# A change to a kernel

A Trainium2 kernel in Tile. Each change is traced through the code before it is run; then its result is given, and at the end why.

## The kernel

This version passes the check below. Parts that the changes do not touch are left out, as marked.

~~~python
from contextlib import ExitStack
import concourse.bass as bass
import concourse.tile as tile
from concourse import mybir
from concourse.bass import ts
from concourse.masks import make_causal_mask, make_identity
from concourse._compat import with_exitstack
F32 = mybir.dt.float32
BF16 = mybir.dt.bfloat16
AF = mybir.ActivationFunctionType
ALU = mybir.AluOpType
AX = mybir.AxisListType
# ... lines 13 to 36 left out
):
    nc = tc.nc
    B, T, D = x.shape
    HD = W1.shape[1]
    P = 128
    hd = D // H
    scale = float(hd) ** -0.5
    TB = 512
    NTT = TB // P
    NHALF = T // TB
    NC = D // P
# ... lines 48 to 50 left out
    NQ = HD // D
    HB = D // 2
# ... lines 53 to 55 left out
    kvp = ctx.enter_context(tc.tile_pool(name="kvp", bufs=3))
# ... lines 57 to 59 left out
    rowp = ctx.enter_context(tc.tile_pool(name="rowp", bufs=1))
    tmp = ctx.enter_context(tc.tile_pool(name="tmp", bufs=2))
    small = ctx.enter_context(tc.tile_pool(name="small", bufs=2))
    kept = ctx.enter_context(tc.tile_pool(name="kept", bufs=1, space=bass.MemoryType.DRAM))
    ps_st = ctx.enter_context(tc.tile_pool(name="ps_st", bufs=1, space=PSUM))
    ps_po = ctx.enter_context(tc.tile_pool(name="ps_po", bufs=1, space=PSUM))
    ps_l = ctx.enter_context(tc.tile_pool(name="ps_l", bufs=1, space=PSUM))
    ctx.enter_context(tc.manual_schedule())
    blocks = [(b, h) for b in range(B) for h in range(NHALF)]
    NB = len(blocks)
    now = {"PE": 0.0, "DVE": 0.0, "ACT": 0.0, "POOL": 0.0}
    written, left = {}, {}
    shape = [None]
    pool_spans = []
    NEVER = float("inf")
    SYNC, PIPE, SWITCH, TABLE = 100, 250, 150, 1283
# ... lines 76 to 90 left out
        now[engine] = end
# ... lines 92 to 132 left out
    banks = [ps_l.tile([P, TB], F32, tag=f"l{i}", name=f"bank_{i}") for i in range(3)]
    live = [False] * len(banks)
    BANK = "a bank"
    def bank_at():
        free = [left.get(("l", i), 0.0) for i in range(3) if not live[i]]
        return min(free, default=NEVER)
    def lin_bank():
        i = min(
            (i for i in range(3) if not live[i]),
            key=lambda i: left.get(("l", i), 0.0),
# ... lines 143 to 145 left out
    def copy_out(dst, bank, src, writes=(), last=True):
        key = ("l", bank)
        if sooner([key], writes, 690, 585) == "DVE":
            nc.vector.tensor_copy(dst, src)
            note("DVE", 690, [key], writes)
        else:
            nc.scalar.copy(dst, src)
            note_act(585, None, [key], writes)
        live[bank] = not last
    def combine_out(out, bank, src, other, reads=(), writes=(), op=ALU.add, last=True):
        nc.vector.tensor_tensor(out, src, other, op)
# ... lines 157 to 171 stand in the diff
        r0 = (i * NC + k) * P
        return w[r0 : r0 + P, :]
    def quarter(w, i, kh, fh):
        r0, f0 = kh * HB, i * D + fh * HB
        if w is W2:
            r0, f0 = kh * (HD // 2) + i * HB, fh * HB
        return w[r0 : r0 + HB, f0 : f0 + HB].rearrange("(k p) n -> p k n", p=P)
    def mlp_steps(n):
        return [("u", n, i) for i in range(NQ)] + [("d", n, part) for part in range(4)]
    plan = {
        -1: [("mod", 1), ("turn",), ("mod", 0), ("sums", "k", 0), ("at", 0)]
        + [("load_xa", 1), ("sums", "q", 0), ("k", 0), ("norm_a", 1), ("q", 0), ("columns",)]
        + [("sums", "v", 0), ("at", 1), ("v", 0)],
# ... lines 185 to 217 stand in the diff
    def source_of(step):
        kind = step[0]
        if kind == "u":
            return W1, step[-1]
        if kind == "proj":
# ... lines 223 to 228 left out
    RAW = ((0, 0), (1, 0), (0, 1), (1, 1))
    GATES = {"a": (2, bproj), "m": (5, None)}
    def raw_step(step):
        return step[0] in ("k", "q", "v") and step[1] == 0
# ... lines 233 to 268 left out
    queue_free = [0.0]
    def fetch(upto=NEVER):
        while len(ring) < min(len(order), upto) and (len(ring) < RING or len(ring) - RING in used):
# ... lines 272 to 277 left out
            if len(at) == 4:
                nc.sync.dma_start(w.rearrange("p (k n) -> p k n", n=HB), quarter(*at))
            elif is_sum:
# ... lines 281 to 284 left out
            queue_free[0] = max(queue_free[0], now["PE"]) + 450
# ... lines 286 to 289 left out
    def piece(i):
        fetch()
        assert len(ring) > i
        return ring[i]
    def release(*indices):
        used.update(indices)
        fetch()
    def halves(i):
# ... lines 298 to 306 stand in the diff
        b, h = blocks[n]
        rows = row_tile(f"hat_{n}")
        if is_turned(f"a{n}"):
            for a in range(P // SQ):
                r0 = h * TB + a * P
                nc.sync.dma_start(
                    rows[a * SQ : (a + 1) * SQ, :, :],
                    x[b, r0 : r0 + P, :].rearrange("(t r) d -> r t d", r=SQ),
                )
        else:
            for t in range(NTT):
                nc.sync.dma_start(rows[:, t, :], x[b, h * TB + t * P : h * TB + (t + 1) * P, :])
        return [rows[:, t, :] for t in range(NTT)]
    x_pre = {0: load_x(0)}
    ada = {}
    for i in (1, 0):
        ada[i] = act.tile([P, NC, TB], F32, tag="hT", name=f"ada_{i}", bufs=NQ)
# ... lines 324 to 334 left out
    for some in row_sets:
        count = sum(n for _, n in some)
        rows = tmp.tile([P, TB], F32, tag="y", name=f"rows_{first_row}")[:count, :P]
        r0 = 0
# ... lines 339 to 367 left out
    def parameter_columns():
        rows, r0, count = row_tiles.pop(0)
        bank = lin_bank()
# ... lines 371 to 377 left out
    def modulation(i):
        at = [] if i in ada else take(4)
        part = {kf: halves(j) for kf, j in zip(RAW, at)}
# ... lines 381 to 384 left out
        bank = lin_bank()
        ps = banks[bank][:, :P]
# ... lines 387 to 421 left out
    def half(i, size):
        return slice(i * size, (i + 1) * size)
# ... lines 424 to 427 left out
    def gates(kind):
        i, bias = GATES[kind]
        at = take(4)
        part = {kf: halves(j) for kf, j in zip(RAW, at)}
# ... lines 432 to 437 left out
        bank = lin_bank()
        ps = banks[bank][:B, :]
# ... lines 440 to 455 left out
        for name, row in made:
            kept_rows[name] = kept.tile([B, D], F32, tag=f"kept_{name}", name=f"kept_{name}")
            nc.sync.dma_start(kept_rows[name], row)
    def gate_broadcasts(b, kind):
        for name in [name for name in (f"g{kind}", f"gb{kind}") if name in kept_rows]:
            row = rowp.tile([P, D], F32, tag=f"row{name}", name=f"row_{name}_{b}")
            nc.sync.dma_start(row, kept_rows[name][b : b + 1, :].to_broadcast([P, D]))
            gate_rows[name] = row
    jobs = []
    def add_job(job, reads, first=False):
        at = sum(1 for other in jobs if other[2]) if first else len(jobs)
        jobs.insert(at, (job, reads, first))
    def run_jobs(everything=False):
        while jobs and (
            everything or (now["DVE"] <= now["PE"] and due(jobs[0][1]) <= now["PE"])
        ):
# ... lines 472 to 481 stand in the diff
    def run_pool_jobs(everything=False):
        while pool_jobs and (
            everything or (now["POOL"] <= now["PE"] and due(pool_jobs[0][1]) <= now["PE"])
        ):
            pool_jobs.pop(0)[0]()
    excursions = []
    alone = [True]
    def excursion(job, reads, first=False):
        if alone[0]:
            job()
        else:
            excursions.insert(0 if first else len(excursions), (job, reads))
    def run_excursions(limit=None):
        n = len(excursions) if limit is None else min(limit, len(excursions))
        for _ in range(n):
            excursions.pop(0)[0]()
    def hurry():
        while jobs and due(jobs[0][1]) <= now["PE"] + 500:
            jobs.pop(0)[0]()
        while excursions and due(excursions[0][1]) <= now["PE"] + 500:
            excursions.pop(0)[0]()
    hats, last_rows = {}, []
    def normalize(tiles, key, sources):
# ... lines 505 to 525 left out
        def apply():
            rows = row_tile(f"xh_{key}") if key[0] == "m" else None
# ... lines 528 to 543 left out
    def normalize_tile(xt, key, t, source):
# ... lines 545 to 555 left out
        written["hat", key, t] = NEVER
# ... lines 557 to 567 left out
    def turn_first():
        st = ps_st.tile([P, HPG, TB], F32, tag="st", name="st_turned")
        for t in range(NTT):
            yield [("hat", "a0", t)], []
            for c in range(NC):
                nc.tensor.transpose(st[:, c, ts(t, P)], hats["a0"][t][:, ts(c, P)], ident)
                note_pe(TR, "whole", [("hat", "a0", t)], ["st"])
# ... lines 575 to 581 stand in the diff
            )
            note("DVE", 700, [("hat", key, t)], [])
            if t == NTT - 1:
                ready = now["DVE"] + SYNC
                for a in range(P // SQ):
                    transfers.append((ready, lambda a=a: put(a)))
                transfers.append((ready + 5000, get))
        def put(a):
            nc.sync.dma_start(
                there[:, ts(a, P)].rearrange("(k r) n -> r k n", r=SQ),
                squares[a * SQ : (a + 1) * SQ, :, :],
            )
        def get():
            nc.sync.dma_start(xm, there.rearrange("(c p) n -> p c n", p=P))
            written["spread", key] = queue_free[0] + 5000
        written["spread", key] = NEVER
        for t in range(NTT):
            add_job(lambda t=t: turn(t), [("hat", key, t)])
    def modulated(key, gain, shift, b, guards):
        for t in ("B11", "B21", "B22", "T1", "T2", "T3", "T4"):
            written[key, t] = NEVER
        rows_turned = is_turned(key)
        yield [*(("hat", key, t) for t in range(NTT)), *guards], [] if rows_turned else [BANK]
        got = hats.pop(key)
        xm = act.tile([P, NC, TB], F32, tag="xm", name=f"xm_{key}")
        sums = act.tile([P, 3, 2, HB], F32, tag="t", name=f"t_{key}")
        one, two = slice(0, 2), slice(2, 4)
        left_half, right_half = slice(0, HB), slice(HB, TB)
        part = {
            "B11": xm[:, one, left_half],
            "B21": xm[:, two, left_half],
            "B22": xm[:, two, right_half],
            "T1": xm[:, one, right_half],
            "T2": sums[:, 0, :, :],
# ... lines 616 to 621 stand in the diff
        if rows_turned:
            turn_rows(key, got, xm)
            yield [("spread", key)], []
        for c in range(NC):
            if rows_turned:
                if c:
                    yield [("spread", key)], []
                from_ps, held = xm[:, c, :], ("spread", key)
            elif turned is None:
# ... lines 631 to 633 left out
                for t in range(NTT):
                    if t:
                        yield [("hat", key, t)], []
                    nc.tensor.transpose(banks[bank][:, ts(t, P)], got[t][:, ts(c, P)], ident)
                    note_pe(TR, "whole", [("hat", key, t)], [("l", bank)])
                from_ps, held = banks[bank], ("l", bank)
# ... lines 640 to 656 left out
            if turned is None and not rows_turned:
                live[bank] = False
            if c == 1:
                nc.vector.tensor_tensor(part["T1"], part["T1"], part["B11"], ALU.subtract)
                note("DVE", 700, [at["B11"], at["T1"]], [at["T1"]], port=True)
        nc.vector.tensor_tensor(part["T2"], part["B22"], part["T1"], ALU.subtract)
        note("DVE", 700, [at["B22"], at["T1"]], [at["T2"]], port=True)
        for out, a, b in (("T3", "T2", "B11"), ("T4", "B21", "T2")):
            if turned is None:
                either(part[out], part[a], part[b], ALU.subtract, [at[a], at[b]], [at[out]])
            else:
                nc.vector.tensor_tensor(part[out], part[a], part[b], ALU.subtract)
                note("DVE", 700, [at[a], at[b]], [at[out]], port=True)
    def accumulate(pairs, reads=(), close=True):
        yield reads, [BANK]
        bank = lin_bank()
        for i, (lhsT, rhs) in enumerate(pairs):
            if i:
                yield [], []
            matmul(banks[bank], lhsT, rhs, i == 0, close and i == len(pairs) - 1, reads, bank)
        return bank
    qTs, kTs, vs = {}, {}, {}
    projected, valued = set(), set()
    xm_of, hTs, hidden = {}, {}, set()
    SUMS = (("S1", "A21", "A22", ALU.add), ("S2", "S1", "A11", ALU.subtract),
            ("S3", "A11", "A21", ALU.subtract), ("S4", "A12", "S2", ALU.subtract))
    LABEL = {id(Wqkv): "qkv", id(W1): "up", id(W2): "down", id(Wproj): "proj"}
    def keep(w, i, a, piece):
        at = kept.tile([P, D], F32, tag=f"kept_{LABEL[id(w)]}_{i}_{a}", name=f"kept_{LABEL[id(w)]}_{i}_{a}")
        kept_sums[id(w), i, a] = at
        nc.sync.dma_start(at, piece)
    def weight_sums(step, part):
        w, i = source_of(step)
        stage = act.tile([P, NC, TB], F32, tag="hT", name=f"sums_{step[0]}_{i}", bufs=NQ)
        got = {"A11": part[0, 0], "A12": part[1, 0], "A21": part[0, 1], "A22": part[1, 1]}
        for j, (out, a, b, op) in enumerate(SUMS):
            got[out] = stage[:, j, :].rearrange("p (k n) -> p k n", n=HB)
            nc.gpsimd.tensor_tensor(got[out], got[a], got[b], op)
            keys = [("sums", *step, x) for x in (a, b)]
            note("POOL", 1290, keys, [("sums", *step, out)])
            keep(w, i, out, stage[:, j, :])
        return got
    IN_PLACE = (("A22", "A21", "A22", ALU.add, "S1"), ("A21", "A11", "A21", ALU.subtract, "S3"),
                ("A11", "A22", "A11", ALU.subtract, "S2"), ("A12", "A12", "A11", ALU.subtract, "S4"))
    def preparation():
# ... lines 702 to 704 left out
            stage = act.tile([P, NC, TB], F32, tag="hT", name=f"prep_{LABEL[id(w)]}_{i}", bufs=NQ)
# ... lines 706 to 712 left out
        while loaded:
            if todo:
                load(*todo.pop(0))
            w, i, got, ready = loaded.pop(0)
# ... lines 717 to 724 left out
    def run_preparation(everything=False):
# ... lines 726 to 736 left out
    def sum_weights(step):
        at = take(4)
        part = {kf: halves(j) for kf, j in zip(RAW, at)}
# ... lines 740 to 743 left out
    def strassen(step, x, dest, target, row, done, put=None, after={}):
        name = "_".join(map(str, step))
        raw = raw_step(step)
        if raw:
            at, w = summed.pop(step)
# ... lines 749 to 753 left out
        def product(a, t, bank=None):
            start = bank is None
            reads = [(x, t)] + ([("sums", *step, a)] if raw and a[0] == "S" else [])
            for i in range(2):
                for k in range(2):
                    if i + k:
                        yield [], []
                    elif start:
                        yield reads, [BANK]
                        bank = lin_bank()
                    else:
                        yield reads, [("l", bank)]
# ... lines 766 to 774 stand in the diff
                release(at_of[a])
            if t in after:
                after[t]()
            return bank
        def blocks_of(bank):
            return banks[bank].rearrange("p (i n) -> p i n", n=HB)
        def place(f, t, bank, other=None, reads=(), last=True):
            if put is not None:
                put(f, t, bank, blocks_of(bank), other, reads, last)
            elif other is None:
# ... lines 785 to 787 left out
        def partial(kind):
            return tmp.tile([P, 2, HB], F32, tag=kind, name=f"{kind}_{name}", bufs=1)
        k1, k2, k4 = "p1", "u2", "u4"
        a = yield from product("A11", "B11")
        p1 = partial("p1")
        copy_out(p1, a, blocks_of(a), [k1], last=False)
        before = tail_key[0]
# ... lines 795 to 803 left out
        if not early:
            a = yield from product("A12", "B21", a)
            place(0, 0, a)
        c = yield from product("S1", "T1")
        u4 = partial("u4")
        combine_out(u4, c, blocks_of(c), u2, [k2], [k4], last=False)
        d = yield from product("S3", "T3")
        place(1, 1, d, u4, [k4], last=False)
        key = ("tail", *step)
        def tail():
            yield from product("S4", "B22", c)
            place(0, 1, c, u2, [k2])
            yield from product("A22", "T4", d)
            place(1, 0, d, u2, [k2])
            if raw:
                release(*at)
            written[key] = 0.0
            done()
# ... lines 822 to 830 stand in the diff
            f"a{n}",
            lambda f, t: dst[:, half(f, 2), half(t, HB)],
            (tag, n),
            False,
            done,
        )
    def project_v(step):
        n = step[1]
        yield [("free for v", n)], []
        def valued_now():
            valued.add(n)
            written["v done", n] = 0.0
        v = kvp.tile([P, NTT, D], F32, tag="v", name=f"v_{n}", bufs=2)
        vs[n] = v
        yield from strassen(
            step,
            f"a{n}",
            lambda f, t: v[:, half(t, 2), half(f, HB)],
# ... lines 849 to 852 left out
    residual, stored = {}, {}
# ... lines 854 to 859 left out
    LANDING = 10000
    def add_to(xt, other, reads, writes, op=ALU.add):
        either(xt, xt, other, op, [*reads, *writes], writes)
    def half_sums(n, t):
        att = qTs[n]
        one, two = slice(0, 2), slice(2, 4)
        left_half, right_half = slice(0, HB), slice(HB, TB)
        key = f"p{n}"
# ... lines 868 to 877 left out
        part = xm_of[key]
        if t == "T2":
            part[t] = tmp.tile([P, 2, HB], F32, tag="t2", name=f"t2_{n}", bufs=1)
# ... lines 881 to 884 left out
    def project_half(n):
# ... lines 886 to 894 left out
        def put(f, t, bank, ps, other, reads, last):
# ... lines 896 to 898 left out
            gate = gate_rows["ga"][:, c].unsqueeze(1).to_broadcast([P, 2, HB])
            if other is None:
                combine_out(y, bank, ps, gate, [("row", "ga")], [ky], ALU.mult, last=last)
            else:
                combine_out(y, bank, ps, other, reads, [ky], last=last)
                add_to(y, gate, [("row", "ga")], [ky], ALU.mult)
            add_to(residual[n][:, half(t, 2), c], y, [ky], [("xr", n, 2 * t), ("xr", n, 2 * t + 1)])
        def done():
            run_pool_jobs(True)
            normalize([residual[n][:, t, :] for t in range(NTT)], f"m{n}", [("xr", n, t) for t in range(NTT)])
            written["normal", n] = 0.0
        after = {"B11": lambda: half_sums(n, "T3"), "B21": lambda: half_sums(n, "T4")}
        yield from strassen(("proj", n), f"p{n}", None, None, True, done, put, after)
    def project_out(n):
        at = take(NC)
        yield [("attended", n)], []
        attT = qTs[n]
        tiles = [residual[n][:, t, :] for t in range(NTT)]
        for t, xt in enumerate(tiles):
            xt_job = lambda t=t, xt=xt: add_to(xt, gate_rows["gba"], [("row", "gba")], [("xr", n, t)])
# ... lines 919 to 927 stand in the diff
            if last:
                while len(begun) <= max(t, 1):
                    yield from begin(len(begun))
# ... lines 931 to 942 stand in the diff
            combine_out(y, bank, banks[bank], gate_rows["ga"], [("row", "ga")], [ky], ALU.mult)
            if last:
                run_pool_jobs(True)
                nc.vector.tensor_tensor(xt, xt, y, ALU.add)
                note("DVE", 700, [ky, ("xr", n, t)], [("xr", n, t)], port=True)
                following = normalize_tile(xt, f"m{n}", t, ("xr", n, t))
# ... lines 949 to 951 left out
            else:
                add_to(xt, y, [ky], [("xr", n, t)])
# ... lines 954 to 957 left out
        if not last:
            normalize(tiles, f"m{n}", [("xr", n, t) for t in range(NTT)])
    def up(step):
        _, n, q = step
# ... lines 962 to 975 left out
        written["g", n, q] = NEVER
        hT = act.tile([P, NC, TB], F32, tag="hT", name=f"hT_{n}_{q}", bufs=NQ)
        hTs[n, q] = hT
        yield from strassen(
            step,
            f"m{n}",
            lambda f, t: hT[:, half(f, 2), half(t, HB)],
# ... lines 983 to 987 left out
    def settle(n, f, t, y, ky):
        c = half(f, HB)
        gate = gate_rows["gm"][:, c].unsqueeze(1).to_broadcast([P, 2, HB])
        keys = [("xr", n, 2 * t), ("xr", n, 2 * t + 1)]
        add_to(y, gate, [("row", "gm")], [ky], ALU.mult)
# ... lines 993 to 1001 stand in the diff
        at = iter(take(NQ * len(DOWN_ORDER[part])))
        places = {
            "B11": (0, left_half), "B12": (0, right_half),
            "B21": (1, left_half), "B22": (1, right_half),
        }
# ... lines 1007 to 1014 left out
        def product(operand):
            kh, tokens = places[operand]
            reads = [(n, operand), ("g", n, 2 * kh), ("g", n, 2 * kh + 1)]
            bank = None
            for i in range(NQ):
                p = next(at)
                for k in range(2):
                    c = 2 * i + k
                    hT = hTs[n, 2 * kh + c // NC][:, c % NC, tokens]
                    for m in range(2):
                        if bank is None:
                            yield reads, [BANK]
                            bank = lin_bank()
# ... lines 1028 to 1034 stand in the diff
            return bank, banks[bank].rearrange("p (i n) -> p i n", n=HB)
        def last_product(u3, next_pieces):
            kh, tokens = places["B21"]
            c = half(1, HB)
            gate = gate_rows["gm"][:, c]
            xr = residual[n]
            b, h = blocks[n]
            for m in range(2):
                nc.vector.tensor_tensor(u3[:, m, :], u3[:, m, :], gate, ALU.mult)
                nc.vector.tensor_tensor(xr[:, m, c], xr[:, m, c], u3[:, m, :], ALU.add)
                note("DVE", 800, [key("u3")], [("xr", n, m)])
            for m in range(2):
                yield [(n, "B21")], [BANK]
                bank = lin_bank()
                for i in range(NQ):
                    for k in range(2):
# ... lines 1051 to 1053 left out
                        hT = hTs[n, 2 * kh + at_q // NC][:, at_q % NC, tokens]
# ... lines 1055 to 1063 left out
                r0 = h * TB + m * P
                nc.sync.dma_start(out[b, r0 : r0 + P, :], xr[:, m, :])
            release(*next_pieces)
        def stage(kind, tag, bufs=1):
# ... lines 1068 to 1071 left out
        if part == 0:
            yield [("g", n, 0), ("g", n, 1), "prepared"], []
            combine(nc.vector, "B12", "B12", "B11")
            bank, ps = yield from product("B11")
# ... lines 1076 to 1078 left out
            bank, ps = yield from product("B12")
            got["u5"] = stage("p5", "u4")
            copy_out(got["u5"], bank, ps, [key("u5")])
        elif part == 1:
            bank, ps = yield from product("B22")
# ... lines 1084 to 1088 left out
            bank, ps = yield from product("B21")
# ... lines 1090 to 1094 left out
        elif part == 2:
            bank, ps = yield from product("B22")
# ... lines 1097 to 1102 left out
        else:
            u2, u5 = got["u2"], got["u5"]
            bank, ps = yield from product("B11")
# ... lines 1106 to 1113 left out
            bank, ps = yield from product("B21")
            y = stage("y21", "y", 2)
            y_key("y21", True)
            combine_out(y, bank, ps, u3, [key("u3")], [key("y21")])
            settle(n, 1, 0, y, key("y21"))
            store(n, 0)
            for q in range(NQ):
                hTs.pop((n, q))
    def perform(step):
        kind = step[0]
        if kind == "mod":
            yield from modulation(step[1])
        elif kind == "columns":
            parameter_columns()
        elif kind == "turn":
            yield from turn_first()
        elif kind == "gates":
            yield from gates(step[1])
        elif kind == "load_xa":
            x_pre[step[1]] = load_x(step[1])
            written["x", f"a{step[1]}"] = now["PE"] + 6000
# ... lines 1135 to 1149 stand in the diff
            normalize(x_pre.pop(step[1]), key, [("x", key)] * NTT)
        elif kind == "at":
            n = step[1]
            guards = [("m used", n - 3)] if n > 2 else [("v done", 0)] if n == 2 else []
            start(modulated(f"a{n}", *columns_of["a"], blocks[n][0], guards))
        elif kind == "beside":
            start(perform(step[1]))
        elif kind == "sums":
            sum_weights(step[1:])
        elif kind == "mt":
            n = step[1]
            guards = [("v done", n + 1)]
            start(modulated(f"m{n}", *columns_of["m"], blocks[n][0], guards))
        elif kind == "k":
            yield [("free for k", step[1])], []
            yield from project_T(step, kTs, kvp, "kT", lambda: None)
        elif kind == "q":
            yield from project_T(step, qTs, act, "qT", lambda: projected.add(step[1]))
        elif kind == "v":
            yield from project_v(step)
        elif kind == "preps":
            prepared[0] = [preparation(), 0.0]
            written["prepared up"] = written["prepared"] = NEVER
        elif kind == "rows":
            gate_broadcasts(*step[1:])
        elif kind == "proj":
            n = step[1]
            written["hat", f"m{n}", 0] = NEVER
            yield from (project_out if n in plain_proj else project_half)(n)
        elif kind == "u":
            yield from up(step)
        elif kind == "d":
            yield from down(*step[1:])
    def linear(windows):
        for w in windows:
            for step in plan[w]:
                yield from perform(step)
# ... lines 1187 to 1207 left out
    def linear_wait():
        return min((wait_of(thread[1]) for thread in threads()), default=NEVER)
    def work():
        if linear_wait() == NEVER:
# ... lines 1212 to 1214 left out
        if linear_wait() == NEVER:
            run_preparation(True)
        assert linear_wait() < NEVER
        before = spent[0]
        advance(min(threads(), key=lambda thread: wait_of(thread[1])))
# ... lines 1220 to 1233 left out
    def until(condition):
        while not condition():
            work()
    def step_aside(reads, writes):
        while threads():
            if linear_wait() == NEVER:
                hurry()
            own, other = wait_of((reads, writes)), linear_wait()
# ... lines 1242 to 1247 left out
        while BANK in writes and bank_at() == NEVER:
# ... lines 1249 to 1284 left out
    units = [u for ng in groups for u in score_units(*ng)]
# ... lines 1286 to 1289 left out
    unit_at = [0]
# ... lines 1291 to 1295 left out
    def diagonals(parts, sc):
        if parts[-1][4] == parts[0][4]:
            first, span = parts[0][3] - P, len(parts) * P
# ... lines 1299 to 1316 left out
    def scores_by_heads(n, g, parts, reads):
        h = blocks[n][1]
        for some in (range(HPG - 1), range(HPG - 1, HPG)):
            step_aside(reads, [BANK])
            of = {j: lin_bank() for j in some}
            for qt, kh, c0, w, gg in parts:
                for j, bank in of.items():
                    r = slice(j * hd, (j + 1) * hd)
                    nc.tensor.matmul(
# ... lines 1326 to 1330 left out
                        skip_group_check=True,
# ... lines 1332 to 1348 left out
    def scores_at_once(n, g, parts, reads):
# ... lines 1350 to 1352 left out
        for qt, kh, c0, w, gg in parts:
            for j in range(HPG):
                r = slice(j * hd, (j + 1) * hd)
                nc.tensor.matmul(
# ... lines 1357 to 1361 left out
                    skip_group_check=True,
# ... lines 1363 to 1376 left out
    def split_maxima(n, g, h):
# ... lines 1378 to 1385 left out
        ready = due([("mx", n, g)])
# ... lines 1387 to 1392 left out
        for _ in range(4):
# ... lines 1394 to 1398 left out
    def maxima_rows():
        while rows_due:
# ... lines 1401 to 1411 left out
            row = tmp.tile([P, TB], BF16, tag="mrow", name=f"mrow_{n}_{g}")
# ... lines 1413 to 1419 left out
    def weights_T(n, g, parts):
# ... lines 1421 to 1425 left out
        for k, c0, w, gg in parts:
            row = m_rows[n, gg]
            for j in range(HPG):
                r = slice(j * hd, (j + 1) * hd)
                nc.tensor.matmul(
# ... lines 1431 to 1435 left out
                    skip_group_check=True,
                )
        for k, c0, w, gg in parts:
            kT = keys_of(n, k // NTT)
            for j in range(HPG):
                r = slice(j * hd, (j + 1) * hd)
                nc.tensor.matmul(
# ... lines 1443 to 1447 left out
                    skip_group_check=True,
# ... lines 1449 to 1470 left out
    def weigh(n, g, parts, pT, slot, last):
# ... lines 1472 to 1477 left out
        for k, c0, w, _ in parts:
            v = vs[n - h + k // NTT]
            for j in range(HPG):
                r = slice(j * hd, (j + 1) * hd)
                nc.tensor.matmul(
# ... lines 1483 to 1487 left out
                    skip_group_check=True,
# ... lines 1489 to 1495 left out
        bank = lin_bank()
# ... lines 1497 to 1543 left out
    def add_weights(n, g, parts, pT, slot):
# ... lines 1545 to 1547 left out
        acc, first = totals[n, g]
        for _, c0, w, _ in parts:
# ... lines 1550 to 1558 left out
    def attend():
        previous = None
        for n in range(NB):
            h = blocks[n][1]
            slots = []
            mine = sum(exp_need(parts) for g in range(NC) for parts in weight_units(n, g))
            for g in range(NC):
                nxt = groups.index((n, g)) + 1
                n_slots = len(weight_units(n, g))
                over = n_slots - 1 if g % 2 == 0 else n_slots
                for k in range(n_slots):
                    upto = len(units)
# ... lines 1571 to 1573 left out
                        if (n, g) == (0, NC - 1) and k < n_slots - 1:
                            upto = lo + k
                        if k == n_slots - 1 and nxt + 1 < len(groups):
                            upto += max(1, len(score_units(*groups[nxt + 1])) // n_slots)
                    slots.append((g, k, n_slots, upto))
            mine += sum(score_need(*unit) for unit in units[unit_at[0] : slots[-1][3]])
# ... lines 1580 to 1585 stand in the diff
                parts = weight_units(n, g)[k]
                while rows_due and any((n, part[3]) not in m_rows for part in parts):
                    maxima_rows()
                pT, slot = weights_T(n, g, parts)
                run_excursions(1)
                pace(exp_need(parts))
# ... lines 1592 to 1594 left out
                for i in (n, n + 1) if h == 0 else (n,):
                    written["free for v", i] = 0.0
                if k > 0:
                    add_weights(n, g, [part for part in parts if part[3] == g], pT, slot)
# ... lines 1599 to 1603 left out
                while unit_at[0] < upto:
# ... lines 1605 to 1612 left out
    def close(n, g, parts, pT, slot, last):
        until(lambda: n - blocks[n][1] + parts[-1][0] // NTT in valued)
        own, other = [[part for part in parts if (part[3] == g) == of] for of in (True, False)]
        weigh(n, g, own, pT, slot, last)
        if other:
            shared[n, g + 1] = other, pT, slot
        elif parts[0][0] > 0 and (n, g) != first_end:
            free_p.append(slot)
        if parts[0][0] == 0:
            totals[n, g] = (pT, slot)
            if (n, g) in shared:
                more, pT, slot = shared.pop((n, g))
                weigh(n, g, more, pT, slot, False)
                add_weights(n, g, more, pT, slot)
                if (n, g) != first_end:
                    free_p.append(slot)
        if last:
            finish(n, g)
    def next_scores():
        until(lambda: units[unit_at[0]][0] in projected)
        scores(*units[unit_at[0]])
        unit_at[0] += 1
    def pace(ns):
        stream["due"] += ns * stream["rate"]
    def exp_need(parts):
        used = parts[-1][1] + parts[-1][2]
        return 600 + 900 * used / TB
    def score_need(n, g, parts):
        ns = 300 + sum(100 + 2100 * w / TB for _, _, _, w, _ in parts)
        return ns + (150 + 550 * len(parts) if parts[0][1] == blocks[n][1] else 0)
# ... lines 1643 to 1648 stand in the diff
        if n > 1:
            written["free for v", n] = NEVER
        if n > 2:
            written["free for k", n] = NEVER
    for t in range(NTT):
        written["att", NB - 1, t] = NEVER
    ident_b = const.tile([P, P], BF16, tag="ident_b", name="ident_b")
    nc.vector.tensor_copy(ident_b, ident)
    normalize(x_pre.pop(0), "a0", [("x", "a0")] * NTT)
    run_jobs(True)
    open_main([-1], 1.0)
    b2_rows = const.tile([P, 2, HB], F32, tag="b2_rows", name="b2_rows")
    nc.scalar.dma_start(b2_rows.rearrange("p a n -> p (a n)"), b2.unsqueeze(0).to_broadcast([P, D]))
    nc.gpsimd.tensor_tensor(b2_rows[:, 1, :], b2_rows[:, 1, :], b2_rows[:, 0, :], ALU.subtract)
    until(lambda: 0 in projected)
    for _ in range(len(TRIANGLE)):
# ... lines 1665 to 1713 left out
    for i, (shape, dtype) in enumerate(_OUTS):
# ... lines 1715 to 1721 left out
~~~

## The check

Each version is built for the chip and then run in the instruction-level simulator with its race detector on. The run must end, and the outputs must be finite and agree with the reference within bounds. A version can fail by a data race, a semaphore race, a deadlock, NaN or inf, wrong values, a read of memory that it has not written, or a refusal by the build. The simulator fills memory that was never written with NaN and refuses most reads of bytes that still belong to an earlier tile. Tile gives a tile its slot at its first write; tiles of one tag take their slots in the order in which the code first writes them, while other ready work may be reordered; a deadlock over slots is found when the kernel is built.

## Change 1, to the kernel above

~~~diff
--- before.py
+++ after.py
@@ -157,15 +157,28 @@
         note("DVE", 690, [("l", bank), *reads], writes)
         live[bank] = not last
     def matmul(ps, lhsT, rhs, start, stop, reads=(), bank=None):
+        if len(rhs.shape) == 3:
+            ps = ps.rearrange("p (a n) -> p a n", a=rhs.shape[1])
         for j in range(HPG):
             r = slice(j * hd, (j + 1) * hd)
+            columns = lhsT[:, j, :] if len(lhsT.shape) == 3 else lhsT[:, r]
             nc.tensor.matmul(
-                ps[r, :], lhsT[:, r], rhs, start=start, stop=stop, skip_group_check=True
+                ps[r], columns, rhs, start=start, stop=stop, skip_group_check=True
             )
         n = 1
         for d in rhs.shape[1:]:
             n *= d
         note_pe(2 * COLUMN * n, "columns", reads, [] if bank is None else [("l", bank)])
+    SQ = 32
+    def token_tile(columns, i, n):
+        if is_turned(f"m{n}"):
+            return columns.rearrange("p (a t r) -> p t a r", t=2, r=SQ)[:, i]
+        return columns[:, ts(i, P)]
+    def row_tiles_of(rows, n):
+        if is_turned(f"m{n}"):
+            tiles = rows.rearrange("(h a t r) d -> h t a r d", h=2, t=2, r=SQ)
+            return [tiles[i // 2, i % 2] for i in range(NTT)]
+        return [rows[ts(i, P), :] for i in range(NTT)]
     MM = 853
     TR = 108
     def rows_of(w, i, k):
@@ -185,33 +198,36 @@
         0: [("load_xa", 2), ("preps",), ("k", 1), ("norm_a", 2), ("gates", "a"), ("q", 1)]
         + [("mod", 4), ("at", 2), ("v", 1), ("mod", 3), ("gates", "m")],
     }
-    late = []
+    late, downs = [], []
     for w in range(1, NB):
         n = w - 1
         m = mlp_steps(n)
         even = blocks[n][1] == 0
         rows_a = [("rows", blocks[n][0], "a")] if even else []
         rows_m = [("rows", blocks[n][0], "m")] if even else []
-        own = m[:1] + ([("load_xa", w + 2)] if w + 2 < NB else []) + m[1:3]
-        own += [("norm_a", w + 2)] if w + 2 < NB else []
+        at = [("at", w + 2)] if w + 2 < NB else []
+        ups = m[:1] + ([("load_xa", w + 2)] if w + 2 < NB else []) + m[1:3]
+        ups += ([("norm_a", w + 2)] if w + 2 < NB else []) + m[3:4] + at
+        head = rows_a + [("load_xr", n)]
+        if w == 1:
+            steps = head + [("k", w + 1), ("proj", n), ("mt", n), ("q", w + 1)]
+        elif w == 2:
+            steps = downs[2:] + [("v", w)] + head + [("proj", n), ("mt", n), ("q", w + 1), ("k", w + 1)]
+        elif w < NB - 1:
+            steps = late + head + [("v", w), ("proj", n), ("mt", n)] + downs + [("q", w + 1), ("k", w + 1)]
+        else:
+            steps = late + head + [("v", w), ("proj", n), ("mt", n)] + downs
+        cut = m[2] if blocks[w][1] == 0 else None
+        i = ups.index(cut) if cut in ups else len(ups)
+        plan[w] = steps + rows_m + ups[:i]
+        late, downs = ups[i:], m[4:]
+        if w == 1:
+            plan[w] += downs[:2]
         if w == NB - 1:
-            steps = late[:1] + [("load_xr", n)] + rows_a + [("proj", n), ("mt", n)] + late[1:]
-            steps += [("v", w)] + rows_m + own + m[3:6]
-            late = m[6:]
-        else:
-            steps = late + [("v", w), ("load_xr", n)] + rows_a + [("proj", n), ("k", w + 1)]
-            if w == 1:
-                steps = [("load_xr", n)] + rows_a + [("k", w + 1), ("proj", n)]
-            steps += [("mt", n), ("q", w + 1)] + rows_m + own
-            at = [("at", w + 2)] if w + 2 < NB else []
-            if blocks[w][1] == 0:
-                late = m[3:4] + at + m[4:]
-            else:
-                steps += m[3:4] + at + m[4:6]
-                late = m[6:]
-        plan[w] = steps
+            plan[w] += late + downs[:2]
+            downs = downs[2:]
     n = NB - 1
-    plan[NB] = [("load_xr", n), late[0], ("beside", ("proj", n)), late[1], ("mt", n)] + mlp_steps(n)
+    plan[NB] = [("load_xr", n), downs[0], ("beside", ("proj", n)), downs[1], ("mt", n)] + mlp_steps(n)
     plain_proj = (NB - 2, NB - 1)
     kept_sums = {}
     column_source = {"k": (Wqkv, 1), "q": (Wqkv, 0), "v": (Wqkv, 2)}
@@ -298,9 +314,9 @@
         return piece(i).rearrange("p (k n) -> p k n", n=HB)
     cond_sb = tmp.tile([P, TB], F32, tag="y", name="cond_sb")[:B, :]
     nc.sync.dma_start(cond_sb, cond)
-    SQ = 32
     def is_turned(key):
-        return key[0] == "a" and int(key[1:]) >= 4
+        n = int(key[1:])
+        return n >= 4 if key[0] == "a" else 4 <= n < NB - 1
     def row_tile(name):
         return tmp.tile([P, NTT, D], F32, tag="hat", name=name, bufs=1)
     def load_x(n):
@@ -472,10 +488,11 @@
             jobs.pop(0)[0]()
     transfers = []
     def run_transfers(everything=False):
-        while transfers and (
-            everything or max(queue_free[0], transfers[0][0]) <= now["PE"]
-        ):
-            ready, transfer = transfers.pop(0)
+        while transfers:
+            i = min(range(len(transfers)), key=lambda i: transfers[i][0])
+            if not everything and max(queue_free[0], transfers[i][0]) > now["PE"]:
+                return
+            ready, transfer = transfers.pop(i)
             queue_free[0] = max(queue_free[0], now["PE"], ready) + 700
             transfer()
     pool_jobs = []
@@ -575,7 +592,7 @@
         first_turned.append(st)
     def turn_rows(key, tiles, xm):
         squares = xm.rearrange("p c (j r) -> p (c j) r", r=P)
-        there = kept.tile([D, TB], F32, tag=f"turned_{int(key[1:]) % 2}", name=f"turned_{key}")
+        there = kept.tile([D, TB], F32, tag=f"turned_{key[0]}{int(key[1:]) % 2}", name=f"turned_{key}")
         def turn(t):
             nc.vector.transpose(
                 squares[:, :, ts(t, SQ)], tiles[t].rearrange("p (k r) -> p k r", r=SQ)
@@ -616,6 +633,12 @@
             "T3": sums[:, 1, :, :],
             "T4": sums[:, 2, :, :],
         }
+        if rows_turned and key[0] == "m":
+            tokens = xm.rearrange("p c (a h n) -> p c h a n", h=2, n=2 * SQ)
+            part["B11"], part["T1"] = tokens[:, one, 0], tokens[:, one, 1]
+            part["B21"], part["B22"] = tokens[:, two, 0], tokens[:, two, 1]
+            for i, t in enumerate(("T2", "T3", "T4")):
+                part[t] = sums[:, i, :, :].rearrange("p c (a n) -> p c a n", n=2 * SQ)
         xm_of[key] = part
         at = {t: (key, t) for t in part}
         turned = first_turned.pop() if key == "a0" else None
@@ -766,9 +789,13 @@
                     if a in at_of and a not in w:
                         w[a] = halves(at_of[a])
                     first, second = w[a][:, k, :], xm_of[x][t][:, k, :]
-                    lhsT, rhs = (second, first) if row else (first, second)
+                    if x[0] == "p":
+                        lhsT, rhs = token_tile(second, i, int(x[1:])), first
+                    else:
+                        lhsT, rhs = (second, first) if row else (first, second)
+                        lhsT = lhsT[:, ts(i, P)]
                     matmul(
-                        banks[bank][:, ts(i, HB)], lhsT[:, ts(i, P)], rhs,
+                        banks[bank][:, ts(i, HB)], lhsT, rhs,
                         start and i + k == 0, k == 1, reads, bank,
                     )
             if a in at_of:
@@ -822,9 +849,14 @@
         written[key] = NEVER
         tail_key[0] = key
         start(tail())
+    def key_tag(n):
+        return "odd_kT" if n % 2 else f"even_kT_{n // 2 % 2}"
     def project_T(step, store, pool, tag, done):
         n = step[1]
-        dst = pool.tile([P, NC, TB], F32, tag=tag, name=f"{tag}_{n}")
+        if tag == "kT":
+            dst = pool.tile([P, NC, TB], F32, tag=key_tag(n), name=f"{tag}_{n}", bufs=1)
+        else:
+            dst = pool.tile([P, NC, TB], F32, tag=tag, name=f"{tag}_{n}")
         store[n] = dst
         yield from strassen(
             step,
@@ -919,9 +951,11 @@
             pool_jobs.append((xt_job, [("xr", n, t)]))
         last = n == NB - 1
         begun = []
+        def tokens(c, t):
+            return token_tile(attT[:, c, half(t // 2, HB)], t % 2, n)
         def begin(t):
             bank = yield from accumulate(
-                [(attT[:, c, ts(t, P)], piece(at[c])) for c in range(NC - 1)], [("att", n)], False
+                [(tokens(c, t), piece(at[c])) for c in range(NC - 1)], [("att", n)], False
             )
             begun.append(bank)
         for t, xt in enumerate(tiles):
@@ -931,12 +965,12 @@
                 bank = begun[t]
                 yield [("att", n, t)], []
                 matmul(
-                    banks[bank], attT[:, NC - 1, ts(t, P)], piece(at[NC - 1]), False, True,
+                    banks[bank], tokens(NC - 1, t), piece(at[NC - 1]), False, True,
                     [("att", n, t)], bank,
                 )
             else:
                 bank = yield from accumulate(
-                    [(attT[:, c, ts(t, P)], piece(at[c])) for c in range(NC)], [("att", n)]
+                    [(tokens(c, t), piece(at[c])) for c in range(NC)], [("att", n)]
                 )
             y = tmp.tile([P, D], F32, tag="y", name=f"y_{n}_{t}", bufs=2)
             ky = y_key("proj", True)
@@ -993,9 +1027,9 @@
         add_to(residual[n][:, half(t, 2), c], y, [ky], keys)
     def store(n, t):
         b, h = blocks[n]
+        rows = row_tiles_of(out[b, h * TB : (h + 1) * TB, :], n)
         for i in (2 * t, 2 * t + 1):
-            r0 = h * TB + i * P
-            nc.sync.dma_start(out[b, r0 : r0 + P, :], residual[n][:, i, :])
+            nc.sync.dma_start(rows[i], residual[n][:, i, :])
         stored[n + 1] = max(stored.get(n + 1, 0.0), due([("xr", n, 2 * t), ("xr", n, 2 * t + 1)]))
     def down(n, part):
         left_half, right_half = slice(0, HB), slice(HB, TB)
@@ -1028,7 +1062,7 @@
                         else:
                             yield [], []
                         matmul(
-                            banks[bank][:, ts(m, HB)], hT[:, ts(m, P)], halves(p)[:, k, :],
+                            banks[bank][:, ts(m, HB)], token_tile(hT, m, n), halves(p)[:, k, :],
                             c + m == 0, c == 2 * NQ - 1, reads, bank,
                         )
                 release(p)
@@ -1135,15 +1169,16 @@
         elif kind == "load_xr":
             n = step[1]
             b, h = blocks[n]
-            if n == NB - 2:
-                xr = kvp.tile([P, NTT, D], F32, tag="kT", name=f"xr_{n}")
+            if n % 2:
+                yield [("free for xr", n)], []
+                spare = key_tag(min(n + 3, NB))
+                xr = kvp.tile([P, NTT, D], F32, tag=spare, name=f"xr_{n}", bufs=1)
             else:
                 xr = xrp.tile([P, NTT, D], F32, tag="xr", name=f"xr_{n}")
             residual[n] = xr
-            for t in range(NTT):
-                r0 = h * TB + t * P
-                nc.sync.dma_start(xr[:, t, :], x[b, r0 : r0 + P, :])
-                landed = max(now["PE"], stored.get(n, 0.0)) + LANDING + 700 * t
+            for t, rows in enumerate(row_tiles_of(x[b, h * TB : (h + 1) * TB, :], n)):
+                nc.sync.dma_start(xr[:, t, :], rows)
+                landed = max(now["PE"], stored.get(n - 1, 0.0)) + LANDING + 700 * t
                 written["xr", n, t] = landed
         elif kind == "norm_a":
             key = f"a{step[1]}"
@@ -1580,6 +1615,7 @@
             stream["rate"] = planned_time(n) / mine * (0.7 if n == 0 else 1.0)
             written["free for k", n + 2 if n % 2 else n + 1] = 0.0
             written["free for k", n + 1] = 0.0
+            written["free for xr", n - 1] = 0.0
             for g, k, n_slots, upto in slots:
                 if (n, g) == groups[-1]:
                     margin[0] = -2000
@@ -1643,6 +1679,7 @@
     needs = sum(exp_need(parts) for n in range(NB) for g in range(NC) for parts in weight_units(n, g))
     needs += sum(score_need(*unit) for unit in units)
     for n in range(NB):
+        written["free for xr", n] = 0.0 if n == NB - 1 else NEVER
         written["attended", n] = NEVER
         written["v done", n] = NEVER
         written["m used", n] = NEVER
~~~

### Trace

1. The hunks, in order.
- `matmul`: a 3-D `rhs` reshapes `ps`; a 3-D `lhsT` is cut as `lhsT[:, j, :]`.
- `SQ` moved earlier, new `token_tile`, `row_tiles_of`: a permuted token order for turned `m` blocks.
- `plan`: new step order; `downs` of one block move into the next window.
- `is_turned`: `m` keys with 4 <= n < NB-1 become turned.
- `run_transfers`: earliest ready first.
- `turn_rows`: DRAM tag `turned_{a|m}{parity}`.
- `modulated`: 4-D views of `xm` and `sums`.
- `product`: `token_tile` for `p` keys.
- `project_T`: tags `odd_kT`, `even_kT_0`, `even_kT_1`, bufs=1.
- `project_out`, `store`, `down`: permuted tokens.
- `load_xr`: odd n borrow a key tag; `stored.get(n - 1)`.
- `attend` and setup: the key `"free for xr"`.

2. Sizes. `one, two` cover NC = 4, so D = 512 and HB = 256. `lhsT[:, j, :]` is SQ = 32 wide, which fits hd = 32, HPG = 4; the definitions of H and HPG are left out. NB is not printed; NB = 8 with NHALF = 2 serves as the example. Turned `m` blocks are then 4, 5, 6.

3. Is the permutation consistent? `token_tile` splits a 256-token half as a*64 + t*32 + r. For tile i, column group j = a gives output partition 32a + r, holding token h*256 + a*64 + i*32 + r. `row_tiles_of` uses `(h a t r)` with `tiles[i // 2, i % 2]`: the same token at (a, r). For i = 3, a = 2, r = 5: 256 + 128 + 32 + 5 = 421 on both sides.

4. `turn_rows` for an `m` key. `turn(t)` writes `squares[32a + rd, k, 32t + r]` = hat tile t, token (a, r), feature 32k + rd. `put(a)` sends it to `there[32k + rd, 128a + 32t + r]`. With tile t = 2h + t', the column is 128a + 64h + 32t' + r. The view `(a h n)`, n = 64, reads exactly that: a outer, h, n = 32t' + r. For fixed h the flat order (a n) is 64a + 32t' + r, the natural order within the half. So `hT` comes out in natural token order, and `token_tile(hT, m, n)` re-permutes it to match `residual[n]`.

5. Operand shapes. `part[t][:, k, :]` on `[P, 2, 4, 64]` yields `[P, 4, 64]`; `ps` `[P, 256]` becomes `[P, 4, 64]`, contiguous, so the written columns and `start` flags are unchanged. The strides stay inside the partition row: 128 elements per `a` in the views of `xm`. `T1 - B11` is `[P, 2, 4, 64]` on every operand, and T2 to T4 are reshaped to match. `lhsT[:, j, :]` is a contiguous `[P, 32]`. `part["T1"]` is still the right-half tokens with c in `one`, updated after `c == 1`. The gain and shift lines 640 to 656 are left out; `from_ps` there is the whole `xm[:, c, :]`.

6. The row DMAs. DRAM side `[4, 32, 512]`, SBUF side `xr[:, t, :]` `[128, 512]`: 65,536 elements each, contiguous last dim, partitions from dim 0. The Trainium skill does not say whether differing ranks are accepted; its DMA page speaks of DRAM copies with dims split differently completing, measured on another chip generation only, so this rests on equal counts and order. Block 7 is unturned, so `last_product` with its plain `out[b, r0 : r0 + P, :]` is right provided it serves only n = NB-1; the calling lines are left out.

7. The plan, NB = 8, u/d for MLP steps.
- w=1, here and below without the `rows` steps: xr0, k2, proj0, mt0, q2, u0_0, xa3, u0_1, u0_2, norm3, u0_3, at3, d0_0, d0_1.
- w=2: d0_2, d0_3, v2, xr1, proj1, mt1, q3, k3, u1_0, xa4, u1_1; late = u1_2, norm4, u1_3, at4.
- w=3: late, xr2, v3, proj2, mt2, d1 x4, q4, k4, u2 x4, at5.
- w=7: xr6, v7, proj6, mt6, d5 x4, u6 x4, d6_0, d6_1.
- plan[8]: xr7, d6_2, proj7, d6_3, mt7, MLP 7.
Every step appears once. d(n) completes before u(n+1), so the NQ `hT` slots are not oversubscribed.

8. Key slots. k0, k4 on `even_kT_0`; k2, k6 on `even_kT_1`; odd k on `odd_kT`. xr1 takes `key_tag(4)` = `even_kT_0`, after attend(1) has read k0 (`"free for xr", n - 1` is set at the start of attend(2)). Its last reader is d1 in window 3, ahead of k4. xr3 takes `even_kT_1` between k2 and k6; d3 precedes k6 in window 5. xr5 takes `key_tag(8)` = `even_kT_0` after k4. xr7 takes `even_kT_0` too; d5 finished in window 7 and its flag starts at 0.0. k3 reuses k1's slot, flagged free at attend(2). Even `xr`: xr2 loads after d0, xr4 after d2 in window 4. Three 8 KiB slots as before.

9. Gate rows: can a deferred `down` meet the wrong batch's gate? `settle` reads `gate_rows["gm"]` when it is traced. `rows_m` for even n stands after `downs`. Window 3: d1 (batch 0) x4, then rows(1, "m"). d2 in window 4 and d3 in window 5 both precede rows(2, "m"). Window 1 loads rows(0, "m") before d0. `rows_a` for batch 1 heads window 3, after proj1 in window 2; its Strassen tail is followed by `late` steps, and the `"hat"` chain of mt1 needs its `done`, which u1 in window 2 awaited.

10. Slots `xm`, `t` and `hat`. Window 3 now starts `at4` in `late`, and `mt2` after it. `modulated` allocates `xm` only after its guards, `("v done", n + 1)` for m2 and `("m used", 1)` for a4. Live: a3 until v3, a4 until v4, m2 from after v3: two at a time. In window 5, a5 leaves at v5, a6 stays, m4 enters. A turned key first writes `xm` in the `turn` jobs, after that same yield. `hat` has bufs=1: xa4 fills it, norm4 normalizes it in place, at4's jobs read it, then `xh_m2` takes it at the end of proj2. If at4's turns were traced later than `apply` of m2, the slot would block; a4's guard `m used 1` is met by u1_3 just before, and v3 plus proj2 lie between. The job timing is in lines partly left out. Window 2: norm4 follows mt1's use by u1_0.

11. DRAM bounce. `put` times are `ready`, `get` is `ready + 5000`, so the minimum pick keeps all four puts ahead of their `get`; ties go to the lowest index. Tile orders the DMAs on each `there` tile.

12. `stored.get(n - 1, 0.0)` feeds only the time estimate `landed`. `SQ` is now defined earlier, and `is_turned` is called only after its definition.

13. Weighing. No fault follows from the printed lines: token order agrees on all four paths, key slots free in order, gates match batches. Open points are the rank-mismatched row DMAs (possible refusal) and the single `hat` slot order (possible deadlock). The riskiest new access is xr borrowing a key slot, closed by `yield [("free for xr", n)], []` and by `downs` standing before `("k", w + 1)`. The forecast is a pass.

Verdict before the run: it passes the check (chance of passing: 66 in 100).

### Result

The version read memory that it had not written, or went out of bounds.

~~~text
RuntimeError: Attempt to read data for sbuf tensor kT_4_8140 (id: 639) accessed memory that's potentially conflicting with
  - xr_1_4862 (line 1175, id: 394)
~~~

## Trying a fix

The message says that a read of `kT_4_8140` (id 639) reached bytes still belonging to `xr_1_4862` (id 394), allocated at line 1175. Both use `even_kT_0`, so the read precedes `kT_4`'s write of those bytes. `next_scores` waits only for `projected`, which `q` fills; `k` ends with `lambda: None`. Formerly `k` stood before `q` in each window, and Strassen's tail chain likely finished it first. The change's `[("q", w + 1), ("k", w + 1)]` reverses this: in window 3, block 4 counts as projected after q4, while k4 is unwritten or lacks its tail's two quadrants. Window 2 has the same slip for k3, as do later windows. Readiness must require both operands. Gating `projected` covers every window and keeps the new order; swapping plan entries would leave the gate dependent on order.

~~~diff
--- before.py
+++ after.py
@@ -701,4 +701,10 @@
     qTs, kTs, vs = {}, {}, {}
     projected, valued = set(), set()
+    operands = set()
+    def operand_done(step):
+        n = step[1]
+        operands.add((step[0], n))
+        if ("k", n) in operands and ("q", n) in operands:
+            projected.add(n)
     xm_of, hTs, hidden = {}, {}, set()
     SUMS = (("S1", "A21", "A22", ALU.add), ("S2", "S1", "A11", ALU.subtract),
@@ -1198,7 +1204,7 @@
         elif kind == "k":
             yield [("free for k", step[1])], []
-            yield from project_T(step, kTs, kvp, "kT", lambda: None)
+            yield from project_T(step, kTs, kvp, "kT", lambda: operand_done(step))
         elif kind == "q":
-            yield from project_T(step, qTs, act, "qT", lambda: projected.add(step[1]))
+            yield from project_T(step, qTs, act, "qT", lambda: operand_done(step))
         elif kind == "v":
             yield from project_v(step)
~~~

Scores of a block are now traced only after both tails, so all four quadrants of its `kT` precede the reads and Tile can order them. No tile or byte is added. `"free for k"` for block n + 1 is cleared as attend(n) begins, before its scores are awaited, so the longer wait should not block itself. Left-out scheduling lines, the single `hat` slot and the new row DMAs could still hide a second fault. A pass is more likely than not. Chance of passing: 72 in 100.

The patched version passed the check.

The pass bears out that the scores ran ahead of the keys. The patch cures the fault: `projected` now waits for both operands, and Tile can order the reads. It gives up only the early tracing of scores before their keys, and keeps the change's plan order. That the old order finished `k` first rests on left-out lines, as the try's "likely" says. The two hunks were tested together; the patched version was not run on a chip.

## Why change 1 failed

The deciding rule comes from the code: a block's scores may be traced once both of its projections have been traced in full. `project_T` sets `store[n] = dst` before `strassen` writes, so an unfinished key tile is already reachable and nothing but the gate holds its reader back.

A chip would likely read residual rows as keys; whether that reaches the output depends on lines left out (not run).

The trace in hindsight. Step 7 wrote "q3, k3" and "q4, k4" and stated "Every step appears once", without setting this against the removed lines, where `("k", w + 1)` preceded `("q", w + 1)`. Step 1 noted a "new step order" and the moved `downs`, but not the swap. No step visited `next_scores`, whose gate stands in the printed lines beside the `k` step's `lambda: None`.

Step 8 checked that xr1's last reader comes "ahead of k4", which holds, but not that k4's writes precede k4's first reader. Step 13 thus closed one side of the slot handover and left the other open.

Smaller slips: step 7's w=7 list omits `late` (u5_2, u5_3 for NB = 8), its w=3 list omits xa5 and norm5, and step 10 places norm4 in window 2, though it runs in window 3. Step 8 says that k3's slot is flagged free at attend(2), but the printed `n + 2 if n % 2 else n + 1` sets that flag already at n = 1; k3's place in window 2 likely puts it later (the lines that open a window are left out). Step 9 says that `rows_a` for batch 1 heads window 3, though `late + head` puts it after u1_2, norm4, u1_3 and at4. Step 6 takes the DMA page's copies with differently split dims as completing, while the page lists them among runs that timed out for too many descriptors. Step 13's two open points, the row DMAs and the `hat` slot, were no faults in this check: the patched version passes with both unchanged.

To carry over. When a change reorders producer steps in a hand-written plan, find each consumer's gate and check that the gate, or the new order, covers every tile the consumer reads. A gate on one producer may have covered another only through the old order.
